# A change to a kernel

A Trainium2 kernel in raw Bass. Each change is traced through the code before it is run; then its result is given, and at the end why.

## The inputs

From the reference program:

~~~python
kernel_name = 'mk_macaron_d2_jaxref_r8_bc55f7'
~~~

The reference program's inputs, by name, type and shape:

~~~text
L0_attn_x: float32 [8, 512, 128]
L0_attn_Wq: float32 [1024, 128]
L0_attn_Wk: float32 [1024, 128]
L0_attn_Wv: float32 [1024, 128]
L0_attn_Wo: float32 [128, 1024]
L0_attn_bo: float32 [128]
L0_ffn_w_gate: float32 [352, 128]
L0_ffn_w_up: float32 [352, 128]
L0_ffn_w_down: float32 [128, 352]
L1_attn_w_qkv: float32 [6, 128, 384]
L1_attn_w_out: float32 [6, 128, 128]
L1_attn_b_out: float32 [6, 128]
L1_attn_gamma: float32 [6, 128]
L1_attn_beta: float32 [6, 128]
L1_ffn_Wg: float32 [8, 128]
L1_ffn_W1: float32 [8, 256, 128]
L1_ffn_W2: float32 [8, 256, 128]
L1_ffn_W3: float32 [8, 128, 256]
~~~

## The kernel

This version passes the check below. Parts that the changes do not touch are left out, as marked.

~~~python
from contextlib import ExitStack
import concourse.bass as bass
from concourse import mybir
F32 = mybir.dt.float32
I32 = mybir.dt.int32
F16 = mybir.dt.float16
ALU = mybir.AluOpType
ACT = mybir.ActivationFunctionType
AX = mybir.AxisListType
ds = bass.ds
P = 128
NB = 8
TPB = 4
SEQ = TPB * P
NT = NB * TPB
HEADS, DH = 16, 64
PAIRS = HEADS // 2
UPP = 2 * TPB
# ... lines 19 to 21 left out
E = 8
# ... lines 23 to 25 left out
NTILES = 2 * NT + 8
# ... lines 27 to 29 left out
SM_EPS = 1e-10
W_ATTN = 64.0
# ... lines 32 to 35 left out
class Chain:
    def __init__(self, eng, sem, base=0):
        self.eng, self.sem, self.base, self.n = eng, sem, base, 0
    def link(self, ins):
        self.n += 1
        ins.then_inc(self.sem, 1)
        self.eng.wait_ge(self.sem, self.base + self.n)
LN_LINKS = 15
FP4_LINKS = 8
def ln_stats(nc, ch, src, w, summed=False):
# ... lines 46 to 80 left out
        last = p.tensor_tensor(y, y, s, ALU.mult)
        ch.link(last)
def ln_apply(nc, src, dst, w, first=0):
    for t in range(src.shape[1]):
        c = slice(first + t, first + t + 1)
        last = nc.vector.tensor_scalar(dst[:, t, :], src[:, t, :], w["mean"][:, c], w["rstd"][:, c], ALU.subtract, ALU.mult)
# ... lines 87 to 97 left out
    ch.link(nc.vector.tensor_reduce(amax, blk(src), AX.X, ALU.max, apply_absolute_value=True))
# ... lines 99 to 109 left out
def ln_scratch(sb, tag, n=TPB):
    return {"stats": sb(f"{tag}_stats", [P, n, 6]), **{x: sb(f"{tag}_{x}", [P, n]) for x in ("mean", "gap", "var", "rstd", "tmp")}}
class Scope:
    def __init__(self, nc, ctx, tag):
        self.nc, self.ctx, self.tag, self.sems = nc, ctx, tag, []
    def sb(self, name, shape, dt=F32):
        return self.ctx.enter_context(self.nc.sbuf_tensor(f"{self.tag}_{name}", shape, dt))
    def bank(self, name, n=1):
        shape = [P, 512] if n == 1 else [P, n, 512]
        return self.ctx.enter_context(self.nc.psum_tensor(f"{self.tag}_{name}", shape, F32))
    def sem(self, name):
        self.sems.append(self.ctx.enter_context(self.nc.semaphore(f"{self.tag}_{name}")))
        return self.sems[-1]
def clear_spent(sp, mem):
    for sem in mem["spent"]:
        sp.sem_clear(sem)
def load_stage(nc, mem, dram):
    with ExitStack() as ctx:
# ... lines 128 to 136 left out
        zeroed, loaded, chain, q_done, dq_done, turned = (
            s.sem(n) for n in ("zeroed", "loaded", "chain", "q_done", "dq_done", "turned"))
        REST = INTER - 2 * P
        with nc.Block() as block:
            @block.sync
            def _(sp):
# ... lines 143 to 152 left out
                for i, name in enumerate(("wqT", "wkT", "wvT")):
                    sp.dma_start(mem["w_attn"][:, i, :], dram[name]).then_inc(mem["attn_w_loaded"], 16)
                sp.dma_start(mem["woT"][:], dram["woT"].rearrange("(g k) n -> k g n", k=P)).then_inc(mem["attn_w_loaded"], 16)
                sp.dma_start(mem["bo"][:], dram["bo"].to_broadcast([P, P])).then_inc(mem["attn_w_loaded"], 16)
            @block.scalar
            def _(act):
# ... lines 159 to 169 left out
                act.dma_start(mem["boutb"][:], dram["b_out"].to_broadcast([P, DEPTH, P])).then_inc(mem["l1_w_loaded"], 16)
# ... lines 171 to 175 left out
            def _(pool):
                ident = mem["ident"]
                nc.gpsimd.memset(ident[:], 0.0).then_inc(dq_done, 1)
# ... lines 179 to 204 left out
                        last = nc.tensor.transpose(banks[i][:, j * P:(j + 1) * P], src[:, j * P:(j + 1) * P], mem["ident"][:])
                    last.then_inc(turned, 1)
        mem["spent"] = s.sems
def ffn_stage(nc, mem, tag, splits=()):
    UT = 2
    UPG = 4
    GT = UT * UPG
    UNITS = NT // UT
    with ExitStack() as ctx:
# ... lines 214 to 229 left out
        (chain, xg_done, xq_done, x_turned, xqT_ready, gu_done, silu_done, h_done, hg_done, hq_done, h_turned,
         hqT_ready, down_done, added, padded, w_scaled, w_hi) = (s.sem(n) for n in (
# ... lines 232 to 234 left out
        HALF = GT * P // 2
        with nc.Block() as block:
# ... lines 237 to 240 left out
            def _(dve):
# ... lines 242 to 250 left out
                def add(n):
                    dve.wait_ge(down_done, n)
                    xt = mem["x"][:, (n - 1) * UT:n * UT, :]
                    nc.vector.scalar_tensor_tensor(out=xt, in0=down[:, 0:UT * P].rearrange("p (t d) -> p t d", d=P), scalar=0.5,
                                                   in1=xt, op0=ALU.mult, op1=ALU.add).then_inc(added, 1)
# ... lines 256 to 275 left out
            def _(pool):
# ... lines 277 to 284 left out
                for n in range(UNITS):
# ... lines 286 to 289 left out
                    nc.gpsimd.tensor_tensor(
# ... lines 291 to 293 left out
                        .to_broadcast([P, UT, INTER // BLK, BLK]), ALU.mult).then_inc(hq_done, 1)
                    if n % UPG == 0 and n + UPG < UNITS:
                        x_part(n // UPG + 1)
                    if n < len(splits):
                        src, hi, lo, scale = splits[n]
# ... lines 299 to 301 left out
            def _(act):
# ... lines 303 to 308 left out
                def x_out(g, k):
                    for j in range(2):
                        act.wait_ge(x_turned, 2 * g + j + 1)
                        nc.scalar.copy(xqT[k][:, j * HALF:(j + 1) * HALF], turn_x[:]).then_inc(xqT_ready, 1)
                x_out(0, 0)
                silu_gate(0)
                for n in range(UNITS):
# ... lines 316 to 323 left out
                    if n < len(splits):
                        src, hi, lo, scale = splits[n]
                        if n == 0:
                            act.wait_ge(mem["moe_w_loaded"], 16 * 4)
                        nc.scalar.mul(src, src, scale).then_inc(w_scaled, 1)
                        act.wait_ge(w_scaled, n + 1)
                        nc.scalar.copy(hi, src).then_inc(w_hi, 1)
                h_out(UNITS - 1)
            @block.tensor
            def _(pe):
# ... lines 334 to 339 left out
                def turn(g):
                    pe.wait_ge(xq_done, g + 1)
                    for j in range(2):
                        if j or g:
                            pe.wait_ge(xqT_ready, 2 * g + j)
                        for t in range(GT // 2):
                            c = j * HALF + t * P
                            last = nc.tensor.transpose(turn_x[:, t * P:(t + 1) * P], xq[:, c:c + P], mem["ident"][:])
                        last.then_inc(x_turned, 1)
                def way_down(n):
# ... lines 350 to 353 left out
                    for t in range(UT):
                        for j in range(3):
                            last = nc.tensor.transpose(turn_h[:, t, j * P:(j + 1) * P], hq[i][:, t, j * P:(j + 1) * P],
                                                       mem["ident"][:])
                    last.then_inc(h_turned, 1)
                    pe.wait_ge(hqT_ready, n + 1)
                    if n:
                        pe.wait_ge(added, n)
# ... lines 362 to 370 left out
                for n in range(UNITS):
                    g, v = divmod(n, UPG)
# ... lines 373 to 383 left out
def norm_stage(nc, mem, tag, splits, w_loaded):
    with ExitStack() as ctx:
# ... lines 386 to 389 left out
        chain, xn_done, t_done, x_hi, x_lo, w_scaled, w_hi = (
            s.sem(n) for n in ("chain", "xn_done", "t_done", "x_hi", "x_lo", "w_scaled", "w_hi"))
        xTb = [s.sb(f"xTb{i}", [P, SEQ]) for i in range(2)]
        with nc.Block() as block:
# ... lines 394 to 397 left out
            def _(dve):
                ch = Chain(dve, chain)
                ln_stats(nc, ch, mem["x"][:], lnw)
                for b in range(NB):
                    dve.wait_ge(t_done, b + 1)
                    ln_apply(nc, mem["x"][:, b * TPB:(b + 1) * TPB, :], xn[b % 2][:], lnw, b * TPB).then_inc(xn_done, 1)
            @block.scalar
            def _(act):
                def weights_high(splits, first):
                    for src, hi, lo, scale in splits:
                        nc.scalar.mul(src, src, scale).then_inc(w_scaled, 1)
                    for i, (src, hi, lo, scale) in enumerate(splits):
                        act.wait_ge(w_scaled, first + i + 1)
                        nc.scalar.copy(hi, src).then_inc(w_hi, 1)
                act.wait_ge(*w_loaded)
                weights_high(splits, 0)
                for b in range(NB):
                    cols = slice(b * SEQ, (b + 1) * SEQ)
                    act.wait_ge(t_done, b + 3)
                    act.wait_ge(x_lo, b + 1)
                    nc.scalar.copy(xTb[b % 2][:], turned[b % 2][:])
                    nc.scalar.copy(mem["xT"][:, 0, cols], turned[b % 2][:]).then_inc(x_hi, 1)
            @block.gpsimd
            def _(pool):
                def weights_low(splits, first):
                    for i, (src, hi, lo, scale) in enumerate(splits):
                        pool.wait_ge(w_hi, first + i + 1)
                        nc.gpsimd.tensor_tensor(lo, src, hi, ALU.subtract)
                weights_low(splits, 0)
                nc.gpsimd.sem_inc(x_lo, 2)
                for b in range(NB):
                    cols = slice(b * SEQ, (b + 1) * SEQ)
                    pool.wait_ge(x_hi, b + 3)
                    nc.gpsimd.tensor_tensor(mem["xT"][:, 1, cols], xTb[b % 2][:], mem["xT"][:, 0, cols], ALU.subtract)\
                      .then_inc(x_lo, 1)
            @block.tensor
            def _(pe):
                nc.tensor.sem_inc(t_done, 2)
                nc.tensor.sem_inc(x_hi, 2)
                for b in range(NB):
                    pe.wait_ge(xn_done, b + 1)
                    pe.wait_ge(x_hi, b + 1)
                    for t in range(TPB):
                        last = nc.tensor.transpose(turned[b % 2][:, t * P:(t + 1) * P], xn[b % 2][:, t, :], mem["ident"][:])
                    last.then_inc(t_done, 1)
        mem["spent"] = s.sems
def attn_stage(nc, mem, tag):
    with ExitStack() as ctx:
        s = Scope(nc, ctx, tag)
# ... lines 447 to 528 stand in the diff
                for g in range(PAIRS_ALL):
                    for head in range(2):
                        if g >= 2:
                            pool.wait_ge(sums_done, g - 1)
                        acc = psum[g % 2][:, head, :]
                        pool.wait_ge(exp_done, 8 * g + 4 * head + 2)
                        nc.gpsimd.tensor_tensor(acc, pT[g % 2][:, head, 0, :], pT[g % 2][:, head, 1, :], ALU.add).then_inc(chain, 1)
                        links += 1
                        pool.wait_ge(chain, links)
                        pool.wait_ge(exp_done, 8 * g + 4 * head + 3)
                        nc.gpsimd.tensor_tensor(acc, acc, pT[g % 2][:, head, 2, :], ALU.add).then_inc(chain, 1)
                        links += 1
                        pool.wait_ge(chain, links)
                        pool.wait_ge(exp_done, 8 * g + 4 * head + 4)
                        nc.gpsimd.tensor_tensor(acc, acc, pT[g % 2][:, head, 3, :], ALU.add).then_inc(added, 1)
                    if g % PAIRS == 3:
                        xt = mem["x"][:, g // PAIRS * TPB:(g // PAIRS + 1) * TPB, :]
                        nc.gpsimd.tensor_tensor(xt, xt, mem["bo"][:].unsqueeze(1).to_broadcast([P, TPB, P]), ALU.add)\
# ... lines 547 to 636 stand in the diff
                    if i == 0 and g >= 2:
                        act.wait_ge(pv_done, g - 1)
                        act.wait_ge(added, 2 * (g - 1))
                    nc.scalar.activation(pT[g % 2][:, head, kt, :], turned[i % 2][:], ACT.Exp).then_inc(exp_done, 1)
# ... lines 641 to 696 stand in the diff
                    nc.tensor.matmul(turned[i % 2][:], kh[k][:, head, tile], both[k][:, 0, head, :], start=True, stop=False)
                    nc.tensor.matmul(turned[i % 2][:], kl[k][:, head, tile], both[k][:, 1, head, :], start=False, stop=True)\
                      .then_inc(t_done, 1)
                def project(g, which):
                    b, pair = divmod(g, PAIRS)
# ... lines 702 to 737 stand in the diff
                    if pair == 0 and g:
# ... lines 739 to 769 stand in the diff
    CT = CB * TPB
    CHUNKS = NB // CB
    RING = 3
    YS = 4
    DESTS = 5
    GROUPS = NTILES // TPB
    PAIRS_ALL = NTILES // 2
    with ExitStack() as ctx:
        s = Scope(nc, ctx, tag)
        lnw = ln_scratch(s.sb, "ln", NT)
        if summed:
            lnw["stats"] = mem["x_stats"]
        rows = mem["rows"]
        xTb = [s.sb(f"xTb{i}", [P, SEQ]) for i in range(2)]
        wide = [P, CT, E]
        logits = s.sb("logits", [P, NT, E])
        rest, key, is1, is2, at1, at2 = (s.sb(n, wide) for n in ("rest", "key", "is1", "is2", "at1", "at2"))
        place = s.sb("place", wide)
        chosen = [s.sb(f"chosen{i}", wide, F16) for i in range(2)]
        v1, v2, k1, ex, p1 = (s.sb(n, [P, CT]) for n in ("v1", "v2", "k1", "ex", "p1"))
        before = s.sb("before", [P, CHUNKS + 1, E], F16)
        here = s.sb("here", [P, E])
        slot, slot_f = s.sb("slot", [P, 2, NT], I32), s.sb("slot_f", [P, 2, CT])
        earlier, ones = s.sb("earlier", [P, P], F16), s.sb("ones", [P, P], F16)
        step_i, step = s.sb("step_i", [P, E + NTILES], I32), s.sb("step", [P, E + NTILES])
        pad = s.sb("pad", [P, ROW])
        count_i = s.sb("count_i", [1, E], I32)
        need, start = s.sb("need", [1, 2 * E]), [s.sb(f"start{i}", [1, 2 * E]) for i in range(2)]
        reach, first = s.sb("reach", [1, NTILES, E]), s.sb("first", [1, NTILES, E])
        of, since, cap = s.sb("of", [1, NTILES]), s.sb("since", [1, NTILES]), s.sb("cap", [1, 1])
        tile_expert, tile_row = s.sb("tile_expert", [1, NTILES], I32), s.sb("tile_row", [1, NTILES], I32)
        xin = [s.sb(f"xin{i}", [P, TPB, ROW]) for i in range(RING)]
        x16 = [s.sb(f"x16_{i}", [P, 2, SEQ], F16) for i in range(2)]
        silu = [s.sb(f"silu{i}", [P, EH]) for i in range(3)]
        g = [s.sb(f"g{i}", [P, EH]) for i in range(4)]
        g16 = [s.sb(f"g16_{i}", [P, 2, 2 * EH], F16) for i in range(4)]
# ... lines 806 to 812 left out
        turned, count_bank, logit_bank, rank_bank, total = h[0:2], h[2], gt, y, h[0:2]
        (chain, consts, pool_chain, xn_done, t_done, x_out, l_done, l_out, copied, gap_done, ex_done, sel_done, rank_done, slot_done,
         summed_up, counted, count_out, padded, scattered) = (s.sem(n) for n in (
             "chain", "consts", "pool_chain", "xn_done", "t_done", "x_out", "l_done", "l_out", "copied", "gap_done", "ex_done",
             "sel_done", "rank_done", "slot_done", "summed_up", "counted", "count_out", "padded", "scattered"))
        x_turned, x_hi, x_lo, hid_done, silu_done, g_done, g_turned, g_hi, g_lo, y_done, y_half, y_out, dest_done, added, both = (
            s.sem(n) for n in ("x_turned", "x_hi", "x_lo", "hid_done", "silu_done", "g_done", "g_turned", "g_hi", "g_lo",
                               "y_done", "y_half", "y_out", "dest_done", "added", "both"))
        x_in = [s.sem(f"x_in{i}") for i in range(RING)]
        scat = [s.sem(f"scat{i}") for i in range(YS)]
        y_loaded = [s.sem(f"y_loaded{b}") for b in range(NB)]
# ... lines 824 to 826 left out
        live = lambda q: 0 <= q < PAIRS_ALL
        parts = lambda q: y[q % 2][:].rearrange("p (t a d) -> p t a d", t=2, a=2)
        with nc.Block() as block:
            @block.sync
            def _(sp):
# ... lines 832 to 845 left out
                for n in range(GROUPS):
                    if n >= RING:
                        sp.wait_ge(g_done, TPB * (n - RING + 1))
                        sp.wait_ge(x_turned, n - RING + 1)
                        sp.wait_ge(dest_done, n - RING + 1)
                    found = ahead.pop(0)
                    for t in range(TPB):
                        sp.dma_start(xin[n % RING][:, t, :], dram_rows[ds(found[t], P), :]).then_inc(x_in[n % RING], 16)
                    if n + 2 < GROUPS:
                        ahead.append(rows_of(n + 2))
                for i in range(YS):
                    sp.wait_ge(scat[i], 32 * (PAIRS_ALL // YS))
                by_token = dram_y.rearrange("(k b t p) d -> p b k t d", k=2, b=NB, t=TPB)
                for b in range(NB):
                    for k in range(2):
                        sp.dma_start(rows[k][:, tiles(b), 0:P], by_token[:, b, k, :, :]).then_inc(y_loaded[b], 16)
                if out is None:
                    return
                for b in range(NB):
                    sp.wait_ge(added, b + 1)
                    sp.dma_start(out[:, tiles(b), :], mem["x"][:, tiles(b), :]).then_inc(mem["stored"], 16)
            @block.gpsimd
            def _(pool):
                nc.gpsimd.memset(earlier[:], 1.0)
                nc.gpsimd.memset(ones[:], 1.0)
# ... lines 871 to 875 left out
                for k in range(2):
                    nc.gpsimd.memset(rows[k][:, :, P:ROW], 0.0)
# ... lines 878 to 883 left out
                for k in range(2):
                    nc.gpsimd.iota(rows[k].bitcast(I32)[:, :, P:P + 1], pattern=[[P, NT], [1, 1]], base=DUMP + k * NT * P,
# ... lines 886 to 888 left out
                for c in range(CHUNKS):
                    pool.wait_ge(slot_done, c + 1)
                    pool.wait_ge(copied, CB * (c + 1))
                    for t in range(c * CT, (c + 1) * CT):
                        for k in range(2):
                            nc.gpsimd.indirect_dma_start(dram_rows, bass.IndirectOffsetOnAxis(slot[:, k, t:t + 1], 0), rows[k][:, t, :],
# ... lines 895 to 902 left out
            def _(dve):
# ... lines 904 to 914 left out
                def gate(c):
# ... lines 916 to 920 left out
                    v.tensor_tensor(v2[:], v2[:], v1[:], ALU.subtract).then_inc(gap_done, 1)
# ... lines 922 to 938 left out
                def norm(c):
                    part = {n: a[:, chunk(c)] for n, a in lnw.items()}
# ... lines 941 to 946 left out
                def x_low(n):
                    dve.wait_ge(x_hi, n + 1)
                    nc.vector.tensor_tensor(x16[n % 2][:, 1, :], xb[:], x16[n % 2][:, 0, :], ALU.subtract).then_inc(x_lo, 1)
                def dests(n):
                    dve.wait_ge(x_in[n % RING], 16 * TPB * (n // RING + 1))
# ... lines 952 to 960 left out
                def g_low(q):
                    dve.wait_ge(g_hi, q + 1)
                    nc.vector.tensor_tensor(g16[q % 4][:, 1, :], gt[q % 2][:], g16[q % 4][:, 0, :], ALU.subtract).then_inc(g_lo, 1)
# ... lines 964 to 1012 left out
                for b in range(NB):
                    xt = mem["x"][:, tiles(b), :]
                    dve.wait_ge(both, b + 1)
                    v.scalar_tensor_tensor(out=xt, in0=total[b % 2][:].rearrange("p (t d) -> p t d", d=P), scalar=0.5 / W_MOE ** 2, in1=xt,
                                           op0=ALU.mult, op1=ALU.add).then_inc(added, 1)
                    if sums:
                        dve.wait_ge(added, b + 1)
# ... lines 1020 to 1022 left out
            def _(act):
                for b in range(NB + 1):
                    if b < NB:
                        act.wait_ge(xn_done, b + 1)
                        nc.scalar.copy(rows[1][:, tiles(b), 0:P], rows[0][:, tiles(b), 0:P]).then_inc(copied, 1)
                        act.wait_ge(t_done, b + 1)
# ... lines 1029 to 1043 left out
                def silu_of(j):
                    act.wait_ge(hid_done, j + 1)
                    nc.scalar.activation(silu[j % 3][:], h[j % 3][:, 0:EH], ACT.Silu, scale=1.0 / W_MOE).then_inc(silu_done, 1)
# ... lines 1047 to 1066 left out
            def _(pe):
# ... lines 1068 to 1087 left out
                for b in range(NB + 1):
                    if b < NB:
# ... lines 1090 to 1093 left out
                            last = nc.tensor.transpose(turned[b % 2][:, t * P:(t + 1) * P], rows[0][:, b * TPB + t, 0:P], mem["ident"][:])
                        last.then_inc(t_done, 1)
# ... lines 1096 to 1108 left out
                nc.tensor.matmul(count_bank[:, 0:E], ones[:], before[:, CHUNKS, :], start=True, stop=True).then_inc(counted, 1)
                def turn_x(n):
                    pe.wait_ge(x_in[n % RING], 16 * TPB * (n // RING + 1))
# ... lines 1112 to 1114 left out
                        last = nc.tensor.transpose(xb[:, t * P:(t + 1) * P], xin[n % RING][:, t, 0:P], mem["ident"][:])
# ... lines 1116 to 1174 left out
                for b in range(NB):
                    pe.wait_ge(y_loaded[b], 32)
                    if b >= 2:
                        pe.wait_ge(added, b - 1)
                    whole = total[b % 2][:].rearrange("p (t d) -> p t d", d=P)
                    for k in range(2):
                        last = nc.tensor.matmul(whole, mem["ident"][:], rows[k][:, tiles(b), 0:P], start=(k == 0), stop=(k == 1))
                    last.then_inc(both, 1)
        mem["spent"] = s.sems
def linear_attn_stage(nc, mem, tag):
    with ExitStack() as ctx:
# ... lines 1186 to 1200 left out
        (chain, xn_done, th_done, hT_done, q_done, k_done, qmax_done, kmax_done, eq_done, ek_done, inv_done, et_done,
         eqT_done, m_done, ms_done, g_done, gs_done, f_done, fs_done, o_done, y_done, biased, stats_done, pool_chain,
         rstd_done) = (s_.sem(n) for n in (
# ... lines 1204 to 1206 left out
        live = lambda s: 0 <= s < STEPS
# ... lines 1208 to 1210 left out
        with nc.Block() as block:
# ... lines 1212 to 1215 left out
            def _(dve):
                ch = Chain(dve, chain)
                ln_stats(nc, ch, mem["x"][:], lnw_x, summed=True)
                def pair_stats(s):
                    pair = slice(batch(s).start, batch(s + 1).stop)
# ... lines 1221 to 1234 left out
                for s in SLOTS:
# ... lines 1236 to 1245 left out
                    if live(s):
                        dve.wait_ge(k_done, s + 1)
                        nc.vector.tensor_reduce(kmax[:, s % 4, :], kb[:].rearrange("p (t c) -> p t c", c=P), AX.X, ALU.max,
                                                negate=True).then_inc(kmax_done, 1)
# ... lines 1250 to 1285 left out
            def _(act):
                act.wait_ge(mem["l1_w_loaded"], 16 * 6)
                for s in SLOTS:
# ... lines 1289 to 1291 left out
                    if live(s + 1):
                        l = (s + 1) // NB
                        act.wait_ge(th_done, s + 2)
                        nc.scalar.activation(hT[(s + 1) % 6][:], th[:], ACT.Identity, bias=mem["betaT"][:, l:l + 1],
                                             scale=mem["gammaT"][:, l:l + 1]).then_inc(hT_done, 1)
# ... lines 1297 to 1331 left out
                            last = nc.tensor.transpose(th[:, tiles[t]], xn[(s + 1) % 4][:, t, :], mem["ident"][:])
# ... lines 1333 to 1351 left out
                            last = nc.tensor.transpose(etb[:, tiles[t]], eq[(s - 1) % 2][:, tiles[t]], mem["ident"][:])
# ... lines 1353 to 1380 left out
def macaron_kernel(nc, dram, out, stages):
    with ExitStack() as ctx:
# ... lines 1383 to 1385 left out
        mem = {
            "x": s.sb("x", [P, NT, P]), "ident": s.sb("ident", [P, P]),
            "rank": s.sb("rank", [P, E]), "x_stats": s.sb("x_stats", [P, NT, 6]),
            "wguT": s.sb("wguT", [P, 2 * INTER]), "wdT": s.sb("wdT", [P, INTER_PAD]),
            "woT": s.sb("woT", [P, PAIRS, P]), "bo": s.sb("bo", [P, P]),
            "w12T": s.sb("w12T", [P, E, 2 * EH]), "w12_16": s.sb("w12_16", [P, 2, E, 2 * EH], F16),
# ... lines 1392 to 1406 left out
        w_attn, w_attn16, w12, w12_16 = (mem[n] for n in ("w_attn", "w_attn16", "w12T", "w12_16"))
# ... lines 1408 to 1448 left out
~~~

## The check

Each version is built for the chip and then run in the instruction-level simulator with its race detector on. The run must end, and the outputs must be finite and agree with the reference within bounds. A version can fail by a data race, a semaphore race, a deadlock, NaN or inf, wrong values, a read of memory that it has not written, or a refusal by the build. The simulator fills memory that was never written with NaN and refuses most reads of bytes that still belong to an earlier tile.

## Change 1, to the kernel above

~~~diff
--- before.py
+++ after.py
@@ -447,82 +447,81 @@
         PAIRS_ALL = NB * PAIRS
         RING = 3
         M_UNIT = 64.0
+        HALF = SEQ // 2
+        QUAD = P // 4
         both = [s.sb(f"both{i}", [P, 2, 2, SEQ], F16) for i in range(RING)]
         kh = [s.sb(f"kh{i}", [P, 2, SEQ], F16) for i in range(RING)]
         kl = [s.sb(f"kl{i}", [P, 2, SEQ], F16) for i in range(RING)]
-        part = [s.sb(f"part_{n}", [P, 2, SEQ], F16) for n in "qk"]
-        vv = [s.sb(f"v{i}", [P, TPB, P]) for i in range(4)]
+        head_of = [[s.sb(f"high_{n}{i}", [P, SEQ], F16) for i in range(2)] for n in "qk"]
+        rest_of = [s.sb(f"low_{n}", [P, SEQ], F16) for n in "qk"]
+        vv = [s.sb(f"v{i}", [P, TPB, P]) for i in range(2)]
         pT = [s.sb(f"pT{i}", [P, 2, TPB, SEQ]) for i in range(2)]
         psum = [mem["w_attn"][:, i, :].rearrange("p (h q) -> p h q", h=2) for i in range(2)]
-        total, rinv = mem["w_attn"][:, 2, 0:SEQ], mem["w_attn"][:, 2, SEQ:2 * SEQ]
-        nmax = [s.sb(f"nmax{i}", [P, P]) for i in range(2)]
-        mrow = [s.sb(f"mrow{i}", [TPB, P], F16) for i in range(2)]
-        oT = [s.sb(f"oT{i}", [P, SEQ]) for i in range(2)]
-        ones = mem["spare"][:, 0:DH]
+        total, packed, rinv = mem["w_attn"][:, 2, 0:HALF], mem["w_attn"][:, 2, HALF:SEQ], mem["w_attn"][:, 2, SEQ:2 * SEQ]
+        nmax = s.sb("nmax", [P, UPP])
+        mrow = s.sb("mrow", [UPP, P], F16)
+        oT = s.sb("oT", [P, SEQ])
+        ones = mem["spare"][:, 0:QUAD]
         score = [s.bank(f"score{i}") for i in range(2)]
         turned = [s.bank(f"turned{i}") for i in range(2)]
         pv, sums, proj, out = (s.bank(n) for n in ("pv", "sums", "proj", "out"))
-        (set_up, proj_done, hi_done, lo_done, v_out, s_done, s_read, t_done, exp_done, chain, added, sums_done, total_done,
-         rinv_done, pv_done, o_done, out_done, biased, x_added) = (s.sem(n) for n in (
-             "set_up", "proj_done", "hi_done", "lo_done", "v_out", "s_done", "s_read", "t_done", "exp_done", "chain",
-             "added", "sums_done", "total_done", "rinv_done", "pv_done", "o_done", "out_done", "biased", "x_added"))
-        s_in = [s.sem(f"s_in{i}") for i in range(RING)]
-        t_in = [s.sem(f"t_in{i}") for i in range(RING)]
-        m_in = [s.sem(f"m_in{i}") for i in range(2)]
-        S_DMAS, T_DMAS = 8, 2
+        max_bank = sums[0:UPP, HALF:HALF + P]
+        (set_up, qk_done, v_done, hi_done, lo_done, v_out, s_done, s_read, m_done, m_out, m_in, t_done, exp_done, chain, added,
+         sums_done, total_done, packed_done, rinv_in, pv_done, o_done, out_done, biased, x_added) = (s.sem(n) for n in (
+             "set_up", "qk_done", "v_done", "hi_done", "lo_done", "v_out", "s_done", "s_read", "m_done", "m_out", "m_in", "t_done",
+             "exp_done", "chain", "added", "sums_done", "total_done", "packed_done", "rinv_in", "pv_done", "o_done", "out_done",
+             "biased", "x_added"))
+        q_in = [s.sem(f"q_in{i}") for i in range(RING)]
+        k_in = [s.sem(f"k_in{i}") for i in range(RING)]
+        Q_DMAS, K_DMAS, R_DMAS = 4, 6, 4
         halves = (slice(0, DH), slice(DH, P))
         live = lambda g: 0 <= g < PAIRS_ALL
         PERIODS = range(-2, PAIRS_ALL + 2)
-        def bank_use(g, j):
-            if g < 0:
-                return j if j < 2 else j - 1
-            if g == PAIRS_ALL - 1:
-                return 9 + 10 * g
-            return 9 + 10 * g + j
-        UNIT_USE = (0, 1, 3, 4, 6, 7, 8, 9)
-        TURN_USE = (5, 2)
-        score_use = lambda g, i: bank_use(g - 1, UNIT_USE[i])
-        turn_use = lambda g, head: bank_use(g - 1 + head, TURN_USE[head])
         with nc.Block() as block:
             @block.sync
             def _(sp):
                 clear_spent(sp, mem)
-                def to_rows(g, which, part_i):
-                    src = part[which]
+                def q_rows(g):
                     k = g % RING
+                    sp.wait_ge(hi_done, 2 * g + 1)
                     for head in range(2):
-                        rows = src[halves[head], part_i, :]
-                        if which == 0 and part_i == 0:
-                            sp.dma_start(both[k][0:DH, :, head, :], rows.unsqueeze(1).to_broadcast([DH, 2, SEQ])).then_inc(s_in[k], 16)
-                        elif which == 0:
-                            sp.dma_start(both[k][DH:P, 0, head, :], rows).then_inc(s_in[k], 16)
-                        elif part_i == 0:
-                            sp.dma_start(kh[k][0:DH, head, :], rows).then_inc(s_in[k], 16)
-                            sp.dma_start(kh[k][DH:P, head, :], rows).then_inc(s_in[k], 16)
-                        else:
-                            sp.dma_start(kl[k][0:DH, head, :], rows).then_inc(t_in[k], 16)
-                def max_row(g, head):
-                    sp.wait_ge(s_read, turn_use(g, head) + 1)
-                    sp.dma_start(both[g % RING][DH:DH + 1, 1, head, :].rearrange("o (t q) -> o t q", q=P), mrow[head][:])\
-                      .then_inc(m_in[head], 16)
-                sp.wait_ge(set_up, RING + 3)
+                        sp.dma_start(both[k][0:DH, :, head, :],
+                                     head_of[0][g % 2][halves[head], :].unsqueeze(1).to_broadcast([DH, 2, SEQ])).then_inc(q_in[k], 16)
+                    sp.wait_ge(lo_done, 2 * g + 1)
+                    for head in range(2):
+                        sp.dma_start(both[k][DH:P, 0, head, :], rest_of[0][halves[head], :]).then_inc(q_in[k], 16)
+                def k_rows(g):
+                    k = g % RING
+                    sp.wait_ge(hi_done, 2 * g + 2)
+                    for head in range(2):
+                        for half in halves:
+                            sp.dma_start(kh[k][half, head, :], head_of[1][g % 2][halves[head], :]).then_inc(k_in[k], 16)
+                    sp.wait_ge(lo_done, 2 * g + 2)
+                    for head in range(2):
+                        sp.dma_start(kl[k][0:DH, head, :], rest_of[1][halves[head], :]).then_inc(k_in[k], 16)
+                def max_row(g):
+                    sp.wait_ge(m_out, g + 1)
+                    sp.dma_start(both[g % RING][DH:DH + 1, 1, :, :].rearrange("o h (t q) -> o (h t) q", q=P), mrow[:]).then_inc(m_in, 16)
+                def spread(g):
+                    sp.wait_ge(packed_done, g + 1)
+                    if g:
+                        sp.wait_ge(o_done, g)
+                    for head in range(2):
+                        for half in range(2):
+                            first = (2 * head + half) * QUAD
+                            sp.dma_start(rinv[halves[head], half * HALF:(half + 1) * HALF],
+                                         packed[first:first + 1, :].unsqueeze(1).to_broadcast([1, DH, HALF])).then_inc(rinv_in, 16)
+                sp.wait_ge(set_up, RING + 2)
                 for g in PERIODS:
-                    if live(g):
-                        max_row(g, 1)
                     if live(g + 2):
                         if g + 2 >= RING:
                             sp.wait_ge(t_done, 8 * (g + 3 - RING))
-                        sp.wait_ge(hi_done, 2 * (g + 2) + 1)
-                        to_rows(g + 2, 0, 0)
-                        sp.wait_ge(lo_done, 2 * (g + 2) + 1)
-                        to_rows(g + 2, 0, 1)
+                        q_rows(g + 2)
+                        k_rows(g + 2)
                     if live(g + 1):
-                        max_row(g + 1, 0)
-                    if live(g + 2):
-                        sp.wait_ge(hi_done, 2 * (g + 2) + 2)
-                        to_rows(g + 2, 1, 0)
-                        sp.wait_ge(lo_done, 2 * (g + 2) + 2)
-                        to_rows(g + 2, 1, 1)
+                        max_row(g + 1)
+                    if live(g - 1):
+                        spread(g - 1)
             @block.gpsimd
             def _(pool):
                 links = 0
@@ -547,90 +546,83 @@
                           .then_inc(biased, 1)
             @block.vector
             def _(dve):
-                def neg_max(g, i):
-                    head, qt = divmod(i, TPB)
-                    use = score_use(g, i)
-                    dve.wait_ge(s_done, use + 1)
-                    nc.vector.tensor_reduce(nmax[head][:, qt:qt + 1], score[use % 2][:], AX.X, ALU.max, negate=True)\
-                      .then_inc(s_read, 1)
-                def max_row(g, head):
-                    use = turn_use(g, head)
-                    dve.wait_ge(s_done, use + 1)
+                def neg_max(g, qt):
+                    if qt == 0 and g:
+                        dve.wait_ge(m_done, g)
+                    for head in range(2):
+                        dve.wait_ge(s_done, 8 * g + 2 * qt + head + 1)
+                        nc.vector.tensor_reduce(nmax[:, head * TPB + qt:head * TPB + qt + 1], score[head][:], AX.X, ALU.max, negate=True)\
+                          .then_inc(s_read, 1)
+                def max_row(g):
+                    dve.wait_ge(m_done, g + 1)
                     if g:
-                        dve.wait_ge(m_in[head], 16 * g)
-                    nc.vector.tensor_scalar(mrow[head][:], score[use % 2][0:TPB, 0:P], 1.0 / M_UNIT, None, ALU.mult)\
-                      .then_inc(s_read, 1)
+                        dve.wait_ge(m_in, 16 * g)
+                    nc.vector.tensor_scalar(mrow[:], max_bank, 1.0 / M_UNIT, None, ALU.mult).then_inc(m_out, 1)
                 def low(g, which):
                     dve.wait_ge(hi_done, 2 * g + 1 + which)
                     scale = (DH ** -0.5 / W_ATTN, 1.0 / W_ATTN)[which]
-                    pair = part[which]
-                    nc.vector.scalar_tensor_tensor(out=pair[:, 1, :], in0=proj[:], scalar=scale, in1=pair[:, 0, :], op0=ALU.mult,
-                                                   op1=ALU.subtract).then_inc(lo_done, 1)
-                def inv_total(g):
+                    nc.vector.scalar_tensor_tensor(out=rest_of[which][:], in0=proj[:], scalar=scale, in1=head_of[which][g % 2][:],
+                                                   op0=ALU.mult, op1=ALU.subtract).then_inc(lo_done, 1)
+                def invert(g):
                     dve.wait_ge(total_done, g + 1)
-                    nc.vector.reciprocal(rinv, total).then_inc(rinv_done, 1)
+                    if g:
+                        dve.wait_ge(rinv_in, 16 * R_DMAS * g)
+                    nc.vector.reciprocal(packed, total).then_inc(packed_done, 1)
                 def normalise(g):
                     dve.wait_ge(pv_done, g + 1)
-                    dve.wait_ge(rinv_done, g + 1)
-                    if g >= 2:
-                        dve.wait_ge(out_done, g - 1)
-                    nc.vector.tensor_tensor(oT[g % 2][:], pv[:], rinv, ALU.mult).then_inc(o_done, 1)
+                    dve.wait_ge(rinv_in, 16 * R_DMAS * (g + 1))
+                    if g:
+                        dve.wait_ge(out_done, g)
+                    nc.vector.tensor_tensor(oT[:], pv[:], rinv, ALU.mult).then_inc(o_done, 1)
                 def add_x(b):
                     dve.wait_ge(out_done, (b + 1) * PAIRS)
                     dve.wait_ge(biased, b + 1)
                     xt = mem["x"][:, b * TPB:(b + 1) * TPB, :]
                     nc.vector.tensor_tensor(xt, out[:].rearrange("p (t d) -> p t d", d=P), xt, ALU.add).then_inc(x_added, 1)
-                nc.vector.memset(nmax[0][:], 0.0)
-                nc.vector.memset(nmax[1][:], 0.0).then_inc(set_up, 1)
                 for i in range(RING):
                     nc.vector.memset(both[i][DH:P, 1, :, :], 0.0)
                     nc.vector.memset(kl[i][DH:P, :, :], 0.0).then_inc(set_up, 1)
                 nc.vector.memset(ones[:], 1.0).then_inc(set_up, 1)
-                dve.wait_ge(set_up, RING + 2)
+                dve.wait_ge(set_up, RING + 1)
                 for i in range(RING):
                     last = nc.vector.memset(kl[i][DH:DH + 1, :, :], M_UNIT)
                 last.then_inc(set_up, 1)
                 for g in PERIODS:
                     if live(g + 1):
                         neg_max(g + 1, 0)
+                    if live(g - 2):
+                        normalise(g - 2)
+                    if live(g + 1):
                         neg_max(g + 1, 1)
-                    if live(g):
-                        max_row(g, 1)
+                    if live(g + 2):
+                        low(g + 2, 0)
                     if live(g + 1):
                         neg_max(g + 1, 2)
                         neg_max(g + 1, 3)
                     if live(g + 2):
-                        low(g + 2, 0)
+                        low(g + 2, 1)
                     if live(g + 1):
-                        max_row(g + 1, 0)
-                    if live(g + 2):
-                        low(g + 2, 1)
+                        max_row(g + 1)
                     if live(g - 1):
-                        inv_total(g - 1)
-                    if live(g + 1):
-                        neg_max(g + 1, 4)
-                        neg_max(g + 1, 5)
-                    if live(g - 1):
-                        normalise(g - 1)
-                    if live(g + 1):
-                        neg_max(g + 1, 6)
-                        neg_max(g + 1, 7)
+                        invert(g - 1)
                     if live(g - 2) and (g - 2) % PAIRS == PAIRS - 1:
                         add_x((g - 2) // PAIRS)
             @block.scalar
             def _(act):
                 def high(g, which):
-                    act.wait_ge(proj_done, 3 * g + 1 + which)
+                    act.wait_ge(qk_done, 2 * g + 1 + which)
                     if g:
-                        act.wait_ge(s_in[(g - 1) % RING], 16 * S_DMAS * ((g - 1) // RING + 1))
-                        act.wait_ge(t_in[(g - 1) % RING], 16 * T_DMAS * ((g - 1) // RING + 1))
+                        act.wait_ge(q_in[(g - 1) % RING], 16 * Q_DMAS * ((g - 1) // RING + 1))
+                        act.wait_ge(k_in[(g - 1) % RING], 16 * K_DMAS * ((g - 1) // RING + 1))
+                    if g >= 2:
+                        act.wait_ge(s_done, 8 * (g - 1))
                     scale = (DH ** -0.5 / W_ATTN, 1.0 / W_ATTN)[which]
-                    nc.scalar.mul(part[which][:, 0, :], proj[:], scale).then_inc(hi_done, 1)
+                    nc.scalar.mul(head_of[which][g % 2][:], proj[:], scale).then_inc(hi_done, 1)
                 def values_in(g):
-                    act.wait_ge(proj_done, 3 * g + 3)
-                    if g >= 4:
-                        act.wait_ge(pv_done, g - 3)
-                    nc.scalar.mul(vv[g % 4][:].rearrange("p t d -> p (t d)"), proj[:], 1.0 / W_ATTN).then_inc(v_out, 1)
+                    act.wait_ge(v_done, g + 1)
+                    if g >= 2:
+                        act.wait_ge(pv_done, g - 1)
+                    nc.scalar.mul(vv[g % 2][:].rearrange("p t d -> p (t d)"), proj[:], 1.0 / W_ATTN).then_inc(v_out, 1)
                 def exp(g, i):
                     head, kt = divmod(i, TPB)
                     act.wait_ge(t_done, 8 * g + i + 1)
@@ -641,56 +633,51 @@
                 def total_out(g):
                     act.wait_ge(sums_done, g + 1)
                     if g:
-                        act.wait_ge(rinv_done, g)
-                    nc.scalar.activation(total, sums[:], ACT.Copy, bias=SM_EPS).then_inc(total_done, 1)
+                        act.wait_ge(packed_done, g)
+                    nc.scalar.activation(total, sums[:, 0:HALF], ACT.Copy, bias=SM_EPS).then_inc(total_done, 1)
                 for g in PERIODS:
                     if live(g):
                         exp(g, 0)
                         exp(g, 1)
-                        exp(g, 2)
                     if live(g + 2):
                         high(g + 2, 0)
                     if live(g):
-                        exp(g, 3)
+                        for i in range(2, 6):
+                            exp(g, i)
                     if live(g + 2):
                         high(g + 2, 1)
+                    if live(g):
+                        exp(g, 6)
+                        exp(g, 7)
                     if live(g - 1):
                         total_out(g - 1)
                     if live(g):
-                        for i in range(4, 7):
-                            exp(g, i)
-                    if live(g + 2):
-                        values_in(g + 2)
-                    if live(g):
-                        exp(g, 7)
+                        values_in(g)
             @block.tensor
             def _(pe):
                 XY = [(0, 0), (0, 1), (1, 0)]
-                def bank_free(use):
-                    if use >= 2:
-                        pe.wait_ge(s_read, use - 1)
-                def scores(g, i):
-                    head, qt = divmod(i, TPB)
-                    use = score_use(g, i)
-                    k = g % RING
-                    if i == 0:
-                        pe.wait_ge(s_in[k], 16 * S_DMAS * (g // RING + 1))
-                    bank_free(use)
-                    nc.tensor.matmul(score[use % 2][:], both[k][:, 0, head, qt * P:(qt + 1) * P], kh[k][:, head, :], start=True,
-                                     stop=True).then_inc(s_done, 1)
-                def max_turned(g, head):
-                    use = turn_use(g, head)
-                    pe.wait_ge(s_read, score_use(g, head * TPB + TPB - 1) + 1)
-                    bank_free(use)
-                    nc.tensor.transpose(score[use % 2][:, 0:P], nmax[head][:], mem["ident"][:]).then_inc(s_done, 1)
+                def scores(g, qt):
+                    if qt == 0:
+                        pe.wait_ge(hi_done, 2 * g + 2)
+                    if g or qt:
+                        pe.wait_ge(s_read, 8 * g + 2 * qt)
+                    for head in range(2):
+                        rows = halves[head]
+                        nc.tensor.matmul(score[head][:], head_of[0][g % 2][rows, qt * P:(qt + 1) * P], head_of[1][g % 2][rows, :],
+                                         start=True, stop=True).then_inc(s_done, 1)
+                def max_turned(g):
+                    pe.wait_ge(s_read, 8 * (g + 1))
+                    if g:
+                        pe.wait_ge(m_out, g)
+                    nc.tensor.transpose(max_bank, nmax[:], mem["ident"][:]).then_inc(m_done, 1)
                 def scores_turned(g, i):
                     head, kt = divmod(i, TPB)
                     k = g % RING
                     tile = slice(kt * P, (kt + 1) * P)
                     if i == 0:
-                        pe.wait_ge(t_in[k], 16 * T_DMAS * (g // RING + 1))
-                    if kt == 0:
-                        pe.wait_ge(m_in[head], 16 * (g + 1))
+                        pe.wait_ge(q_in[k], 16 * Q_DMAS * (g // RING + 1))
+                        pe.wait_ge(k_in[k], 16 * K_DMAS * (g // RING + 1))
+                        pe.wait_ge(m_in, 16 * (g + 1))
                     n = 8 * g + i
                     if n >= 2:
                         pe.wait_ge(exp_done, n - 1)
@@ -702,36 +689,47 @@
                     cols = slice(pair * P, (pair + 1) * P)
                     w = mem["w_attn16"][:, which]
                     x = lambda part_i, first, n: mem["xT"][:, part_i, b * SEQ + first:b * SEQ + first + n]
-                    if which == 0 and g:
-                        pe.wait_ge(v_out, g)
+                    if which == 0:
+                        if g >= 3:
+                            pe.wait_ge(v_out, g - 2)
+                        if g:
+                            pe.wait_ge(lo_done, 2 * g)
                     elif which == 1:
                         pe.wait_ge(lo_done, 2 * g + 1)
-                    elif which == 2:
-                        pe.wait_ge(lo_done, 2 * g + 2)
+                    else:
+                        pe.wait_ge(lo_done, 2 * min(g + 3, PAIRS_ALL))
+                        if g:
+                            pe.wait_ge(v_out, g)
                     if which < 2:
                         for i, (w_part, x_part) in enumerate(XY):
                             last = nc.tensor.matmul(proj[:], w[:, w_part, cols], x(x_part, 0, SEQ), start=(i == 0), stop=(i == 2))
+                        last.then_inc(qk_done, 1)
                     else:
                         for t in range(TPB):
                             for i, (x_part, w_part) in enumerate(XY):
                                 last = nc.tensor.matmul(proj[:, t * P:(t + 1) * P], x(x_part, t * P, P), w[:, w_part, cols],
                                                         start=(i == 0), stop=(i == 2))
-                    last.then_inc(proj_done, 1)
-                def values(g):
+                        last.then_inc(v_done, 1)
+                def add_up(g):
                     pe.wait_ge(added, 2 * (g + 1))
                     if g:
                         pe.wait_ge(total_done, g)
                     for head in range(2):
-                        last = nc.tensor.matmul(sums[halves[head], :], ones[:], psum[g % 2][:, head, :], start=True, stop=True)
+                        for half in range(2):
+                            first = (2 * head + half) * QUAD
+                            last = nc.tensor.matmul(sums[first:first + QUAD, 0:HALF], ones[:],
+                                                    psum[g % 2][:, head, half * HALF:(half + 1) * HALF], start=True, stop=True)
                     last.then_inc(sums_done, 1)
-                    pe.wait_ge(v_out, g + 1)
-                    if g:
-                        pe.wait_ge(o_done, g)
-                    for kt in range(TPB):
-                        for head in range(2):
-                            last = nc.tensor.matmul(pv[halves[head], :], vv[g % 4][:, kt, halves[head]], pT[g % 2][:, head, kt, :],
-                                                    start=(kt == 0), stop=(kt == TPB - 1))
-                    last.then_inc(pv_done, 1)
+                def values(g, kt):
+                    if kt == 0:
+                        pe.wait_ge(v_out, g + 1)
+                        if g:
+                            pe.wait_ge(o_done, g)
+                    for head in range(2):
+                        last = nc.tensor.matmul(pv[halves[head], :], vv[g % 2][:, kt, halves[head]], pT[g % 2][:, head, kt, :],
+                                                start=(kt == 0), stop=(kt == TPB - 1))
+                    if kt == TPB - 1:
+                        last.then_inc(pv_done, 1)
                 def output(g):
                     pair = g % PAIRS
                     pe.wait_ge(o_done, g + 1)
@@ -739,31 +737,34 @@
                         pe.wait_ge(x_added, g // PAIRS)
                     for t in range(TPB):
                         tile = slice(t * P, (t + 1) * P)
-                        last = nc.tensor.matmul(out[:, tile], oT[g % 2][:, tile], mem["woT"][:, pair, :],
+                        last = nc.tensor.matmul(out[:, tile], oT[:, tile], mem["woT"][:, pair, :],
                                                 start=(pair == 0 and t == 0), stop=(pair == PAIRS - 1), skip_group_check=True)
                     last.then_inc(out_done, 1)
-                pe.wait_ge(set_up, RING + 3)
+                pe.wait_ge(set_up, RING + 2)
                 for g in PERIODS:
                     for i in range(UPP):
-                        if live(g + 1):
-                            scores(g + 1, i)
                         if live(g):
                             scores_turned(g, i)
-                        if i == 1 and live(g):
-                            max_turned(g, 1)
-                        if i == 2 and live(g + 2):
+                        if i % 2 == 0 and live(g + 1):
+                            scores(g + 1, i // 2)
+                        if i == 1 and live(g + 2):
                             project(g + 2, 0)
-                        if i == 3:
-                            if live(g - 2):
-                                output(g - 2)
-                            if live(g + 2):
-                                project(g + 2, 1)
-                            if live(g + 1):
-                                max_turned(g + 1, 0)
-                            if live(g - 1):
-                                values(g - 1)
-                        if i == 6 and live(g + 2):
-                            project(g + 2, 2)
+                        if i == 3 and live(g - 2):
+                            output(g - 2)
+                        if i == 5 and live(g + 2):
+                            project(g + 2, 1)
+                    if live(g - 1):
+                        add_up(g - 1)
+                        values(g - 1, 0)
+                    if live(g + 1):
+                        max_turned(g + 1)
+                    if live(g - 1):
+                        values(g - 1, 1)
+                    if live(g):
+                        project(g, 2)
+                    if live(g - 1):
+                        values(g - 1, 2)
+                        values(g - 1, 3)
         mem["spent"] = s.sems
 def expert_stage(nc, mem, tag, out=None, summed=False, sums=False):
     CB = 2
~~~

### Trace

1. The diff, hunk by hunk.
- Buffers: `part` becomes `head_of` (two slots each for q and k) and `rest_of` (one slot each). `vv` drops from 4 slots to 2, and `nmax`, `mrow` and `oT` drop to one. `w_attn[:, 2]` is cut into `total` (256), `packed` (256) and `rinv` (512). `max_bank = sums[0:8, 256:384]` is new.
- Semaphores: `qk_done`, `v_done`, `m_done`, `m_out`, `m_in`, `packed_done`, `rinv_in`, `q_in`, `k_in`.
- SP: `q_rows`, `k_rows`, one `max_row`, and a new `spread`.
- DVE: `neg_max` takes two heads per tile, `max_row` reads `max_bank`, `invert` writes `packed`, and `normalise` runs one period later.
- ACT: new waits in `high`, `total_out` reads half of `sums`, and `values_in(g)` runs in period g.
- PE: `scores` uses the high parts only. `max_turned` writes into the `sums` bank. `add_up` writes four quadrants, `values` is split by kt, and `project(g, 2)` moves to the end of period g.

2. Set-up counts. Three `kl` memsets, `ones` and the `M_UNIT` memset make 5. SP and PE wait for `RING + 2` = 5, and DVE waits for 4 before overwriting row 64. Every column of `nmax` is written by `neg_max` before the transpose, so its removed memsets are not missed.

3. Shapes. The transpose of `nmax` [128, 8] gives [8, 128], which is `max_bank`. Column `head * 4 + qt` matches `"o h (t q) -> o (h t) q"`, since the h step is 512 = 4 × 128. `add_up` writes 32 partitions at 0, 32, 64 and 96 with `ones` [128, 32], all legal column tiles in separate quadrants. `spread` copies row `(2 * head + half) * 32` to 64 partitions × 256 columns, so all four blocks of `rinv` are written. The arithmetic holds: the maximum from high parts alone is only a shift, and it enters both the numerator and the sum.

4. Can `high(g)` overwrite `head_of[..][g % 2]` too soon? For g = 2 it waits for `q_in[1]` at 64 and `k_in[1]` at 96, having waited for slot 0 at g = 1, so the DMAs of pair 0 are finished. `s_done >= 8` covers the eight score matmuls of pair 0. `low(0)` precedes through `lo_done`, `project` and `qk_done`. `rest_of` is covered because `low` waits for `hi_done`, which follows those ACT waits. Middle g = 30: `s_done >= 232`, pairs 0 to 28. Closed.

5. The `proj` bank. In period 0 PE issues `project(2,0)` (`lo_done >= 4`), `project(2,1)` (`lo_done >= 5`), then `project(0,2)` with `lo_done >= 6`, which is `low(2,1)`. `project(3,0)` waits for `v_out >= 1`, the read by `values_in(0)`. At the end, `project(62,2)` waits for `min(65, 64) * 2` = 128 and `v_out >= 62`. Each writer is behind the last reader.

6. Single buffers. `normalise(g)` waits for `out_done >= g` before `oT`. `total_out(g)` waits for `packed_done >= g`, and `invert(g)` waits for `rinv_in >= 64g` before `packed`. `spread(g)` waits for `o_done >= g` before `rinv`. `vv[g % 2]` waits for `pv_done >= g - 1`, which is `values(g - 2)`. DMA totals match: 4 for q, 6 for k, 4 for spread. A later batch on each DMA semaphore starts only behind a consumer of the earlier one, so no partial counts mix.

7. Is there a cycle? Period g, PE: `scores_turned(g,0)` needs `m_in >= 16(g+1)`, sent by SP in period g-1 before `spread(g-2)`. `scores(g+1,3)` needs `neg_max(g+1,2)`, which stands behind `low(g+2,0)`; its `project` is at i = 1 and its `high` follows `exp(g,1)`. `project(g+2,1)` at i = 5 needs that same `low`. `values(g-1,0)` needs `o_done >= g-1` from `normalise(g-2)`, whose `rinv_in` comes from SP's `spread(g-2)` at the end of period g-1. `total_out(g-1)` needs `add_up(g-1)`, which needs only the Pool sums. Last trips: period 64 runs `values(63, ..)` and `spread(63)`; period 65 runs `normalise(63)`, `output(63)` and `add_x(7)`. No cycle appears.

8. Now the `sums` bank, which has two tenants. PE writes columns 0:256 in `add_up` and columns 256:384 of partitions 0 to 7 in `max_turned`. ACT reads columns 0:256 of all partitions in `total_out`, and DVE reads `max_bank` in `max_row`. Can PE's next `add_up(g)` meet DVE's `max_row(g+1)`? PE issued `scores_turned(g+1,0)` first, with `pe.wait_ge(m_in, 16 * (g + 1))` at index g+1. That DMA waited for `m_out >= g+2`, so the read is over. In period 64 no newer maximum exists. That pair is ordered.

9. Can `max_turned(g+1)` meet ACT's `total_out(g-1)`? Take g = 1. PE issues `add_up(0)` (`sums_done` = 1), `values(0,0)`, then `max_turned(2)`. Its waits are `pe.wait_ge(s_read, 8 * (g + 1))`, here 24, and `pe.wait_ge(m_out, g)`, here 2. The first is DVE's reading of scores, the second `max_row(1)` from period 0. Neither comes after `total_out(0)`, which ACT starts on `act.wait_ge(sums_done, g + 1)`, behind `exp(1,7)`.
PE's only `total_done` wait is in `add_up`: `pe.wait_ge(total_done, g)`, which for `add_up(0)` is absent and for `add_up(g-1)` reaches only `total_out(g-2)`. `values(g-1,0)` waits for `v_out >= g` (`values_in(g-1)`, a period earlier) and `o_done`. Neither covers it.

10. So from period 1 to period 62, PE writes bank `sums`, quadrant 0, with nothing ordering it against ACT reading the same bank and quadrant. The bytes are disjoint. The Trainium skill's PSUM page says the unit is bank × 32-partition quadrant, that a TensorE write beside a ScalarE read there raises `PSUM_COLLISION` even at disjoint columns, and that guarding must be by bank, not address. DVE's `max_row(g+1)` is likewise unordered with ACT's `total_out(g-1)`; by that page two reads collide as well.

11. Do the other banks share this? `score[0]` and `score[1]` are read only by DVE, behind `s_read`; `turned` only by ACT, behind `exp_done`; `pv` and `out` only by DVE. In `proj` the ACT and DVE reads are ordered by `hi_done`. Only `sums` has this gap.

12. Weighing. Data, shapes, counts and progress hold. The fault is in the `sums` bank: the unordered pair `max_turned(g+1)` against `total_out(g-1)`, first in period 1, and likewise step 10's pair of reads. No wait separates them, though the bytes never overlap. What stays open is whether the checker judges by bank or by bytes. The forecast is a bank conflict.

Verdict before the run: it fails with a data race (chance of passing: 42 in 100).

### Result

The version failed with a data race.

~~~text
PsumBankConflict: PSUM bank conflict (core 0): PE WRITE(at_sums) and the earlier Activation READ(at_sums) both use PSUM bank 5, partitions 0-31, and nothing orders them: the earlier instruction is Activation instruction #101 and engine PE is only synchronized with Activation instructions through #97.
Prior Instruction I-6310 : ACT Activation wait:S[at_sums_done]>=1 out=[dt.float32@m_rows1_set+2048:[[6144, 128], [1, 256]]] in=[dt.float32@at_sums_set:[[512, 128], [1, 256]], 0.0000000001, 1, 0] func=ActivationFunctionType.Copy  update:S[at_total_done]++1
Current Instruction I-8557 :  PE Matmult wait:S[at_m_out]>=2 out=[dt.float32@at_sums_set+256:[[512, 8], [1, 128]]] in=[dt.float32@m_ident_set:[[128, 128], [1, 128]], dt.float32@at_nmax_set:[[8, 128], [1, 8]]] start_tensor_calc=True stop_tensor_calc=True is_transpose=True tile_size=(128, 32) tile_position=(0, 0)  update:S[at_m_done]++1
~~~

## Trying a fix

Step 9 found it: the current PE instruction, with `at_m_out` >= 2, is `max_turned(2)`; the prior Activation, `at_sums_done` >= 1, is `total_out(0)`. Both use bank 5, partitions 0-31. PE is synchronized through Activation #97, short of #101. `max_turned(g)` must wait for `total_done` >= g - 1.

~~~diff
--- before.py
+++ after.py
@@ -670,4 +670,6 @@
                     if g:
                         pe.wait_ge(m_out, g)
+                    if g >= 2:
+                        pe.wait_ge(total_done, g - 1)
                     nc.tensor.transpose(max_bank, nmax[:], mem["ident"][:]).then_inc(m_done, 1)
                 def scores_turned(g, i):
~~~

The wait puts each `max_turned` behind the last `total_out` on that bank; `m_done` then carries the order to DVE's `max_row`. A cycle is the new risk: `total_out(g - 1)` needs `add_up(g - 1)`, all of ACT's `exp(g, i)` and `high(g + 2, 1)`, whose PE work is issued earlier, and `invert(g - 2)` from the period before. The last call needs 62 of 64 counts. A hidden fault in the last periods or in the values remains possible. Chance of passing: 86 in 100.

The patched version passed the check.

The run confirms that `pe.wait_ge(total_done, g - 1)` in `max_turned` is enough for this check; the patched version was not run on a chip. It cures the fault. It gives up overlap: the transpose and the PE work queued behind it now wait for `total_out`. Issuing `max_turned` before `add_up` should also serve, but was not run. The `total_done` wait of `add_up` would then stand ahead of both in place of the patch's wait, which would deadlock in that order, and an `m_out` wait for the newest maximum would stand before `add_up`.

## Why change 1 failed

The deciding rule, one bank × 32-partition quadrant whatever the columns, comes from the message and from the Trainium skill's PSUM page. Before the change the maxima used the `score` banks, read by DVE alone, and the `sums` bank was read by ACT alone.

A chip could be harmed too, whenever the two accesses overlap in time: that page measured such overlaps as `PSUM_COLLISION`, status 1004, with colliding reads mostly returning wrong data.

The trace in hindsight. Step 9 decided it, and periods 1 to 62 are exposed as step 10 says. Step 12's open doubt, bank or bytes, is settled: the checker objects although columns 0:256 and 256:384 do not overlap. Step 8's ordering holds, so the patched version needs no further wait in `add_up`. Step 7 is wrong that `add_up(g-1)` needs only the Pool sums: from its second call on it also waits for `total_done >= g-1`, as step 9 has it. That wait looks one period back, so it closes no cycle. Step 10's second pair, ACT and DVE both reading the bank, was not reported. The patched version does not have it, since `max_row(g+1)` follows `max_turned(g+1)`, now behind `total_out(g-1)`.

To carry over. When a change moves a result into free columns of a PSUM bank that other engines use, list every access to that bank × quadrant and find what orders each pair of accesses by different engines, disjoint columns included.
